# A change to a kernel

A Trainium2 kernel in raw Bass. Each change is traced through the code before it is run; then its result is given, and at the end why.

## The inputs

The reference program's inputs, by name, type and shape:

~~~text
L0_attn_x: float32 [16, 256, 128]
L0_attn_w_attn: float32 [128, 384]
L0_attn_b_attn: float32 [384]
L0_attn_w_proj: float32 [128, 128]
L0_attn_b_proj: float32 [128]
L0_ffn_router_w: float32 [128, 8]
L0_ffn_router_b: float32 [8]
L0_ffn_w1: float32 [8, 128, 1024]
L0_ffn_b1: float32 [8, 1024]
L0_ffn_w2: float32 [8, 512, 128]
L0_ffn_b2: float32 [8, 128]
L1_attn_Wq: float32 [128, 128]
L1_attn_Wk: float32 [128, 128]
L1_attn_Wv: float32 [128, 128]
L1_attn_Wo: float32 [128, 128]
L1_attn_gn_weight: float32 [128]
L1_attn_gn_bias: float32 [128]
L1_ffn_wqkv: float32 [2, 128, 1536]
L1_ffn_q_scale: float32 [2, 64]
L1_ffn_k_scale: float32 [2, 64]
L1_ffn_wo: float32 [2, 512, 128]
L1_ffn_ln_g: float32 [2, 128]
L1_ffn_ln_b: float32 [2, 128]
L1_ffn_w1: float32 [2, 128, 682]
L1_ffn_b1: float32 [2, 682]
L1_ffn_w2: float32 [2, 341, 128]
L1_ffn_b2: float32 [2, 128]
~~~

## The kernel

This version passes the check below. Parts that the changes do not touch are left out, as marked.

~~~python
import numpy as np
from contextlib import ExitStack
from dataclasses import dataclass
from typing import Callable
import concourse.bass as bass
from concourse import mybir
F32 = mybir.dt.float32
BF16 = mybir.dt.bfloat16
ACT = mybir.ActivationFunctionType
ALU = mybir.AluOpType
AX = mybir.AxisListType
P = 128
B, T = 16, 256
N = B * T
# ... lines 15 to 19 left out
LN_EXP = "natural_log_exp_and_others"
# ... lines 21 to 26 left out
def ds(start, size):
    return bass.ds(start, size)
# ... lines 29 to 35 left out
def stage_sems(nc, g, ctx, stage):
# ... lines 37 to 39 left out
    before = g.past_sems
    g.past, g.past_sems = own, sems
    def sem(name):
        sems.append(own.enter_context(nc.semaphore(f"{stage}{g.n}_{name}")))
        return sems[-1]
# ... lines 45 to 57 left out
def nothing(eng):
# ... lines 59 to 88 left out
def local_attention(nc, g, sem, room, layer, prev, load_table=True):
    U = B * CH
# ... lines 91 to 93 left out
    sq, t1, t2, tS, t3, lnn, rn, qk, v, hT = (room[x] for x in ("sq", "t1", "t2", "tS", "t3", "lnn", "rn", "qk", "v", "hT"))
    nm, ls, rl, pr, pt, oT = (room[x] for x in ("nm", "ls", "rl", "pr", "pt", "oT"))
    h_zero, h_low, h_ready, proj_ready, sq_ready = sem("h_zero"), sem("h_low"), sem("h_ready"), sem("proj_ready"), sem("sq_ready")
    shuffled, ts_ready, summed, ss_ready, ln_ready = sem("shuffled"), sem("ts_ready"), sem("summed"), sem("ss_ready"), sem("ln_ready")
# ... lines 98 to 100 left out
    mm = nc.tensor.matmul
# ... lines 102 to 228 left out
    def scalar(act):
        if load_table:
            act.preload_act_table_set(LN_EXP)
        def body(i):
            for s, b, k, j in steps(i):
                u = s - 3
                if runs(u, U):
# ... lines 236 to 238 left out
                    for h in range(2):
                        for t in range(2):
                            ins = act.activation(pr[:, (j - 3) % 2, h, t * P:(t + 1) * P], s_ps[h][:, t * P:(t + 1) * P], ACT.Exp,
                                                 bias=nm[:, (j - 3) % 2, h, t:t + 1], accum_out=ls[:, (j - 3) % 2, h, t:t + 1])
                    ins.then_inc(p_ready, 1)
                if runs(s, U):
# ... lines 245 to 247 left out
                    act.activation(sq[:, j % 2, :], qk_ps[:, :], ACT.Square).then_inc(sq_ready, 1)
                u = s - 4
                if runs(u, U):
# ... lines 251 to 253 left out
                    act.activation(pt[:, j % 2, 1, :], pt_ps[1][:, 0:T], ACT.Copy).then_inc(pt_high, 1)
                u = s - 1
                if runs(u, U):
# ... lines 257 to 262 left out
                    act.activation(v[WIN:P, c, 2, :], v_ps[WIN:P, 0:P], ACT.Copy).then_inc(v_ready, 1)
                u = s - 1
                if runs(u, U):
# ... lines 266 to 268 left out
                    act.activation(lnn[:, :], ss_ps[:, :], ACT.Ln, scale=float(2 ** 20), bias=g.tiny[:, 0:1]).then_inc(ln_ready, 1)
                    act.wait_ge(ln_ready, u + 1)
                    if at_least(u, 1):
                        act.wait_ge(qk_ready, u)
                    act.activation(rn[:, :], lnn[:, :], ACT.Exp, scale=-0.5, bias=g.tiny[:, 1:2]).then_inc(rn_ready, 1)
        rounds(act, 1, B // 2, 1, body)
    def vector(dve):
        def body(i):
            for s, b, k, j in steps(i):
                u = s - 2
                if runs(u, U):
# ... lines 280 to 283 left out
                    dve.scalar_tensor_tensor(qk[:, j % 2, :], rn[:, :], 1e12, t3[:, j % 2, :], ALU.min, ALU.mult).then_inc(qk_ready, 1)
# ... lines 285 to 296 left out
                if runs(s, U):
                    if at_least(s, 1):
                        dve.wait_ge(summed, s)
                    dve.wait_ge(sq_ready, s + 1)
# ... lines 301 to 303 left out
                if runs(u, U):
                    dve.wait_ge(s_ready, u + 1)
                    dve.tensor_reduce(nm[:, j % 2, :, :], g.bank_pair3[:, :, 0:BAND].rearrange("p h (t n) -> p h t n", t=2), AX.X, ALU.max, negate=True).then_inc(nm_ready, 1)
# ... lines 307 to 312 left out
                if j == 0 and runs(b - 2, B):
                    dve.wait_ge(wo_ready, CH * (b - 1))
                    z = tokens(g.z, b - 2)
                    dve.tensor_tensor(z, z_ps, z, ALU.add).then_inc(z_ready, 1)
        rounds(dve, 1, B // 2, 1, body)
    def there(eng, s):
        eng.wait_ge(z_ready, 2 * s + 2)
    def free(eng, bank):
        last = ((shuffled, U), (ln_ready, U), (o_ready, U), (p_ready, U), (p_ready, U), (pt_low, U), (pt_high, U), (z_ready, B))
        eng.wait_ge(*last[bank])
    return Stage(sync=nothing, tensor=tensor, scalar=scalar, vector=vector, gpsimd=gpsimd, there=there, free=free)
def pair_order(pos):
    quadrant, lane = pos // 32, pos % 32
    return 16 * quadrant + np.where(lane < 16, lane, LD // 2 + lane - 16)
def constants():
    f = {}
    eye = np.eye(P, dtype=np.float32)
    f["center"] = eye - np.float32(1 / P)
# ... lines 331 to 337 stand in the diff
    half = np.arange(0, LD, 2, dtype=np.float32)
    inv = (1.0 / np.float32(10000.0) ** (half / np.float32(LD))).astype(np.float32)
    ang = (pos[:, None] * inv[None]).astype(np.float32).astype(np.float64)
    base = ((half + 0.4 * LD) / (1.4 * LD)).astype(np.float64)
    power = (pos - T // 2) / float(WIN // 2)
    sc = base[None] ** power[:, None].astype(np.float64)
    dd = pair_order(ch % LD)
    e = dd % (LD // 2)
    sign = np.where(dd < LD // 2, -1.0, 1.0)[:, None]
    c, s, x = np.cos(ang)[:, e].T, np.sin(ang)[:, e].T * sign, sc[:, e].T
    f["l1_base"] = np.stack([np.concatenate([c * x * 8.0, c / x], 1), np.concatenate([s * x * 8.0, s / x], 1)], 1)
    d8 = ch % SD
    inv8 = (1.0 / np.float32(10000.0) ** (np.arange(0, SD, 2, dtype=np.float32) / np.float32(SD))).astype(np.float32)
    ang8 = (pos[:, None] * inv8[None]).astype(np.float32).astype(np.float64)
    c, s = np.cos(ang8)[:, d8 // 2].T, np.sin(ang8)[:, d8 // 2].T * np.where(d8 % 2 == 0, -1.0, 1.0)[:, None]
    r8 = SD ** -0.5
    f["l0_tab"] = np.stack([np.concatenate([c * r8, c], 1), np.concatenate([s * r8, s], 1)], 1)
    c, s = np.cos(ang8)[:, d8 % 4].T, np.sin(ang8)[:, d8 % 4].T * np.where(d8 < 4, -1.0, 1.0)[:, None]
    gam = 1.0 - 2.0 ** (-5.0 - (ch // SD)[:, None])
    up, down = gam ** pos[None].astype(np.float64) * r8, gam ** -pos[None].astype(np.float64)
# ... lines 358 to 371 stand in the diff
    q, n = np.arange(P)[:, None], np.arange(P)[None]
    own_first = np.where((q < WIN) & (n >= WIN), P + q - n, q - n)
    b["band_q"] = np.where((np.concatenate([q - n, own_first], 1) >= 0) & (np.concatenate([q - n, own_first], 1) <= WIN), 0, MASKED)
    f = {k: np.ascontiguousarray(v.reshape(P, -1), np.float32) for k, v in f.items()}
    b = {k: v.reshape(P, -1) for k, v in b.items()}
    return f, b
def layer_norm(nc, g, sem, room, src, dst, center, mean, shift=False, gain=None, bias=None, load=None, begin=None, prev=None, load_table=True):
    W = 2 * T
    U = N // W
    NB = 4
    LAG = 2
    sq, lnv, rstd = (room[x] for x in ("norm_sq", "norm_lnv", "norm_rstd"))
    h_zero, h_low, h_ready, c_ready, sq_ready = sem("h_zero"), sem("h_low"), sem("h_ready"), sem("c_ready"), sem("sq_ready")
    var_ready, ln_ready, r_ready, normed_ready, done = sem("var_ready"), sem("ln_ready"), sem("r_ready"), sem("normed_ready"), sem("done")
    cb, vb = g.bank[0:NB], g.bank[NB:2 * NB]
    loads, empty, arrived = begin if begin is not None else (None, None, None)
    def part(x, s):
        return x[:, s * W:(s + 1) * W]
# ... lines 390 to 410 left out
    def tensor(pe):
        for s in range(U + 1):
            if s < U:
# ... lines 414 to 422 left out
                if s >= NB:
                    pe.wait_ge(normed_ready, s - NB + 1)
                nc.tensor.matmul(cb[s % NB], center, part(dst if shift else src, s), start=True, stop=True).then_inc(c_ready, 1)
            u = s - 1
            if u >= 0:
                pe.wait_ge(sq_ready, u + 1)
                if u < NB and prev is not None:
                    prev.free(pe, NB + u)
                if u >= NB:
                    pe.wait_ge(ln_ready, u - NB + 1)
                nc.tensor.matmul(vb[u % NB], mean, sq[:, u % NB, :], start=True, stop=True).then_inc(var_ready, 1)
    def scalar(act):
        if load_table:
            act.preload_act_table_set(LN_EXP)
        for s in range(U + LAG):
            u = s - LAG
            if u >= 0:
                act.wait_ge(var_ready, u + 1)
                if u >= 2:
                    act.wait_ge(r_ready, u - 1)
                act.activation(lnv[:, u % 2, :], vb[u % NB], ACT.Ln, bias=g.tiny[:, 2:3]).then_inc(ln_ready, 1)
            if s < U:
                act.wait_ge(c_ready, s + 1)
                if s >= NB:
                    act.wait_ge(var_ready, s - NB + 1)
                act.activation(sq[:, s % NB, :], cb[s % NB], ACT.Square).then_inc(sq_ready, 1)
            if u >= 0:
                act.wait_ge(ln_ready, u + 1)
                if u >= NB:
                    act.wait_ge(normed_ready, u - NB + 1)
                act.activation(rstd[:, u % NB, :], lnv[:, u % 2, :], ACT.Exp, scale=-0.5).then_inc(r_ready, 1)
    def vector(dve):
        for u in range(U):
            dve.wait_ge(r_ready, u + 1)
            dve.tensor_tensor(part(dst, u), cb[u % NB], rstd[:, u % NB, :], ALU.mult).then_inc(normed_ready, 1)
            if gain is not None:
                dve.wait_ge(normed_ready, u + 1)
# ... lines 460 to 468 left out
def norm_room(ctx, nc, g):
    W = 2 * T
    shapes = dict(norm_sq=[P, 4, W], norm_lnv=[P, 2, W], norm_rstd=[P, 4, W])
    return {k: ctx.enter_context(nc.sbuf_tensor(f"{k}{g.n}", v, F32)) for k, v in shapes.items()}
def norm_alone(nc, g, src, dst, center, mean, gain=None, bias=None, begin=None, at_end=nothing):
    with ExitStack() as ctx:
        g.n += 1
        sem, past_sems = stage_sems(nc, g, ctx, "ln")
        norm = layer_norm(nc, g, sem, norm_room(ctx, nc, g), src, dst, center, mean, gain=gain, bias=bias, begin=begin)
        in_one_block(nc, past_sems, [norm])
def gated_ffn(nc, g, sem, room, layer, last, prev):
    W = 2 * T
    U = N // W
# ... lines 482 to 487 left out
    def part(x, s):
        return x[:, ds(s * W, W)] if not isinstance(s, int) else x[:, s * W:(s + 1) * W]
# ... lines 490 to 545 left out
        if bank in down_bank:
# ... lines 547 to 550 left out
def attended_layers(nc, g, late):
    W = 2 * T
    with ExitStack() as ctx:
        g.n += 1
        sem, past_sems = stage_sems(nc, g, ctx, "l1")
        def of(name):
            return lambda x: sem(f"{name}_{x}")
        def sb(name, shape):
            return ctx.enter_context(nc.sbuf_tensor(f"l1{g.n}_{name}", shape, F32))
# ... lines 560 to 562 left out
        room = {k: sb(k, v) for k, v in shapes.items()}
        at = 0
# ... lines 565 to 574 left out
def project_residual(nc, g, w, bias):
    W = 2 * T
    U = N // W
    with ExitStack() as ctx:
        g.n += 1
        sem, past_sems = stage_sems(nc, g, ctx, "pj")
        out_ready, x_ready = sem("out_ready"), sem("x_ready")
        block = ctx.enter_context(nc.Block())
        def part(x, s):
            return x[:, ds(s * W, W)] if not isinstance(s, int) else x[:, s * W:(s + 1) * W]
# ... lines 585 to 609 left out
TRI = 384
def small_head_softmax(nc, g, w, tab, bias):
    U = B * EACH
# ... lines 613 to 617 left out
    with ExitStack() as ctx:
        g.n += 1
        def sb(name, shape, dt=F32):
            return ctx.enter_context(nc.sbuf_tensor(f"ss{g.n}_{name}", shape, dt))
        sem, past_sems = stage_sems(nc, g, ctx, "ss")
        hT = sb("hT", [P, T])
        xb = sb("xb", [P, 2 * T])
        turn = sb("turn", [P, 2 * T])
# ... lines 626 to 633 left out
        t1, t2 = (g.z[:, 8 * TRI + n * 2 * T:8 * TRI + (n + 1) * 2 * T] for n in range(2))
# ... lines 635 to 639 left out
        mm = nc.tensor.matmul
# ... lines 641 to 646 left out
        def place(k, e, lag):
            n = (EACH * k + e - lag) % (2 * EACH)
            return n // EACH, n % EACH
# ... lines 650 to 721 left out
        def _(pool):
# ... lines 723 to 727 left out
            def total(b, k):
# ... lines 729 to 753 left out
        def _(act):
# ... lines 755 to 773 left out
            def body(i):
                for s, b, k, e in steps(i):
                    u = s - 1
                    if runs(u, U):
# ... lines 778 to 781 left out
                        for t, (c0, c1) in enumerate(((0, P), (P, TRI))):
                            for h in range(2):
                                ins = act.activation(pr[:, ee % SLOTS, h, c0:c1], s_ps[ee % 2][h][:, c0:c1], ACT.Exp,
                                                     bias=nm[:, ee % 2, t, h:h + 1], accum_out=ls[:, ee % 2, t, h:h + 1])
# ... lines 786 to 860 left out
def retention(nc, g, w, tab):
# ... lines 862 to 866 left out
    with ExitStack() as ctx:
        g.n += 1
        def sb(name, shape, dt=F32):
            return ctx.enter_context(nc.sbuf_tensor(f"re{g.n}_{name}", shape, dt))
        sem, past_sems = stage_sems(nc, g, ctx, "re")
        hT = sb("hT", [P, T])
        turn = sb("turn", [P, 2 * T])
# ... lines 874 to 880 left out
        t1 = sb("t1", [P, 2 * T])
# ... lines 882 to 887 left out
        mm = nc.tensor.matmul
# ... lines 889 to 963 left out
        def _(pool):
            def carry(b):
                if at_least(b, 1):
                    pool.wait_ge(vp_ready, b)
                pool.tensor_copy(hT[:, :], tokens(g.hn, b)).then_inc(h_ready, 1)
                pool.wait_ge(h_ready, b + 1)
            def rotate(b, k):
                pool.wait_ge(turned, b + 1)
                pool.tensor_tensor(t2[:, :], turn[:, :], tab[:, 1, :], ALU.mult).then_inc(t2_ready, 1)
# ... lines 973 to 975 left out
                pool.tensor_tensor(qk[:, k, :], t1[:, :], t2[:, :], ALU.add).then_inc(qk_ready, 1)
# ... lines 977 to 989 left out
        def _(act):
            def values(b, k):
# ... lines 992 to 998 left out
                act.activation(vn[:, :], v_ps[:, 0:P], ACT.Copy).then_inc(v_ready, 1)
            def keys(b, k, jj):
# ... lines 1001 to 1003 left out
                act.activation(kz[:, k, jj, :], qk[:, k, T:2 * T], ACT.Copy, scale=g.own8[:, jj:jj + 1]).then_inc(kz_ready, 1)
            def keys_by_token(b):
# ... lines 1006 to 1008 left out
                act.activation(kt[:, :], kt_ps, ACT.Copy).then_inc(kt_ready, 1)
            def body(i):
                for s, b, k, r in steps(i):
                    if r == 0:
                        if runs(b, B):
                            keys_by_token(b)
                        if runs(b - 1, B):
                            act.wait_ge(ol_ready, b)
                            act.activation(tokens(g.hn, b - 1), ol[1 - k][:, 0:T], ACT.Copy).then_inc(out_ready, 1)
# ... lines 1018 to 1028 left out
        def _(dve):
            def rotate(b):
# ... lines 1031 to 1034 left out
                dve.stream_shuffle(turn[:, :], head_ps, [lane ^ 4 for lane in range(32)]).then_inc(turned, 1)
            def state(b, k):
# ... lines 1037 to 1039 left out
                dve.scalar_tensor_tensor(st[:, k, :], st_ps, float(SD), g.head_mean, ALU.mult, ALU.mult).then_inc(st_ready, 1)
            def body(i):
                for s, b, k, r in steps(i):
                    if runs(b, B):
# ... lines 1044 to 1046 left out
                        for jl in range(2):
                            dve.tensor_tensor(pr[:, r, jl, :, :], g.bank_quad3[:, :, jl * T:(jl + 1) * T], g.tri_01.unsqueeze(1).to_broadcast([P, 4, T]), ALU.mult).then_inc(p_ready, 1)
                    if r == 0 and runs(b, B):
                        state(b, k)
                    if r == 1 and runs(b + 2, B):
                        rotate(b + 2)
            rotate(0)
            rotate(1)
# ... lines 1055 to 1149 stand in the diff
            link(dve.tensor_copy(ends[0][:, :], full[:, :]))
            e, k = 0, 1
            while k < EX:
                dve.tensor_copy(ends[1 - e][:, 0:k], ends[e][:, 0:k])
# ... lines 1154 to 1180 stand in the diff
    UP, DOWN = 2 * FH + 2 * WC, FH + P
    DEEP = 4
    with ExitStack() as ctx:
        g.n += 1
        def sb(name, shape, dt=F32):
            return ctx.enter_context(nc.sbuf_tensor(f"ex{g.n}_{name}", shape, dt))
        sem, past_sems = stage_sems(nc, g, ctx, "ex")
        xb = sb("xb", [P, DEEP, P + 1])
        ids = sb("ids", [P, BLOCKS], mybir.dt.uint32)
# ... lines 1190 to 1193 left out
        xb_ready = [sem(f"xb_ready{k}") for k in range(DEEP)]
# ... lines 1195 to 1197 left out
        xT_ps, xT_ready, up_staged, down_staged, g_ready, a_ready, sg_ready, y_ready, down_ready, out_ready, id_ready = (sem(x) for x in names)
        block = ctx.enter_context(nc.Block())
# ... lines 1200 to 1202 left out
        def scattered(u):
            k = u % DEEP
            return stored[k], 16 * (in_turn[k] * (turn - 1) + u // DEEP + 1)
        def expert_of(eng, u):
            return eng.value_load(g.block_expert[0:1, u:u + 1], min_val=0, max_val=EX - 1)
        @block.sync
        def _(sp):
            for s in range(BLOCKS):
# ... lines 1211 to 1217 stand in the diff
        def _(pool):
            for s in range(BLOCKS + 4):
                if s < BLOCKS:
                    e = expert_of(pool, s)
                    if s >= 2:
                        pool.wait_ge(y_ready, s - 1)
                    pool.tensor_copy(w_up[s % 2], g.l0_w1[:, ds(e * UP, UP)]).then_inc(up_staged, 1)
                    pool.wait_ge(up_staged, s + 1)
                u = s - 4
                if u >= 0:
                    pool.wait_ge(id_ready, u + 1)
                    pool.wait_ge(out_ready, u + 1)
                    pool.indirect_dma_start(out=g.token_y, out_offset=bass.IndirectOffsetOnAxis(ap=ids[:, u:u + 1], axis=0),
                                            in_=out[:, u % DEEP, :], in_offset=None).then_inc(stored[u % DEEP], 16)
# ... lines 1232 to 1234 left out
        def _(pe):
            mm = nc.tensor.matmul
# ... lines 1237 to 1241 left out
            for s in range(BLOCKS + 2):
                if s < BLOCKS:
                    pe.wait_ge(xb_ready[s % DEEP], 16 * (s // DEEP + 1))
                    if s >= 1:
                        pe.wait_ge(xT_ready, s)
                    nc.tensor.transpose(g.bank[0][:, 0:P], xb[:, s % DEEP, 0:P], g.ident32).then_inc(xT_ps, 1)
# ... lines 1248 to 1267 left out
        def _(act):
            for s in range(BLOCKS + 1):
                if s < BLOCKS:
# ... lines 1271 to 1273 left out
                    act.activation(xT[:, s % 2, :], g.bank[0][:, 0:P], ACT.Copy).then_inc(xT_ready, 1)
                u, m = s - 1, (s - 1) % 2
                if u >= 0:
# ... lines 1277 to 1279 left out
                    for c in range(WC):
                        at = 2 * FH + WC + c
# ... lines 1282 to 1284 left out
        def _(dve):
            for s in range(BLOCKS + 3):
                u, m = s - 3, (s - 3) % 2
                if u >= 0:
                    dve.wait_ge(down_ready, u + 1)
                    if u >= DEEP:
                        dve.wait_ge(*scattered(u - DEEP))
                    dve.tensor_tensor(out[:, u % DEEP, :], down_ps[m][:, 0:P], w_down[m][:, FH:DOWN], ALU.add).then_inc(out_ready, 1)
                u, m = s - 1, (s - 1) % 2
                if 0 <= u < BLOCKS:
# ... lines 1295 to 1297 left out
                    dve.tensor_copy(w_down[m], g.l0_w2[:, ds(e * DOWN, DOWN)]).then_inc(down_staged, 1)
# ... lines 1299 to 1304 left out
                if s < BLOCKS:
                    dve.wait_ge(xb_ready[s % DEEP], 16 * (s // DEEP + 1))
                    dve.tensor_copy(ids[:, s:s + 1], xb[:, s % DEEP, P:P + 1].bitcast(mybir.dt.uint32)).then_inc(id_ready, 1)
def collect(nc, g, turn):
    with ExitStack() as ctx:
        g.n += 1
        yt = g.z[:, :].rearrange("p (t c) -> p t c", t=TILES)
        sem, past_sems = stage_sems(nc, g, ctx, "co")
        turned, x_ready = sem("turned"), sem("x_ready")
# ... lines 1314 to 1321 left out
        def _(pe):
            for q in range(TILES // 4):
                pe.wait_ge(g.fetched[q], 16 * turn)
# ... lines 1325 to 1330 left out
        def _(dve):
            for q in range(TILES // 4):
                dve.wait_ge(turned, q + 1)
                x = g.x[:, q * 4 * P:(q + 1) * 4 * P]
                dve.scalar_tensor_tensor(x, g.bank[q % 2], 0.5, x, ALU.mult, ALU.add).then_inc(x_ready, 1)
EARLY = ("l0_w1", "l0_w2")
LATE = ("l1_w", "l1_wo", "l1_w1", "l1_w2")
WEIGHTS = dict(router_w=EX, router_b=EX, l0_w1=EX * (2 * FH + 2 * FH // P), l0_w2=EX * (FH + P),
               l0_w=3 * P, l0_qkv_b=3, l0_wp=P, l0_bp=1, r1_w=3 * P, r1_wo=P, r1_gain=1, r1_bias=1,
               l1_w=2 * 3 * CH * P, l1_wo=2 * CH * P, l1_s=2 * 4, l1_gain=2, l1_bias=2, l1_w1=2 * 2 * HID, l1_b1=2 * 6, l1_w2=2 * 3 * P, l1_b2=2)
def split_columns(t, sizes):
    out, at = {}, 0
    for name, n in sizes.items():
        out[name] = t[:, at:at + n]
        at += n
# ... lines 1346 to 1352 stand in the diff
    f, b = ({k: v.shape[1] for k, v in c.items()} for c in (f, b))
    with ExitStack() as ctx:
        def sb(name, shape, dt=F32):
            return ctx.enter_context(nc.sbuf_tensor(name, shape, dt))
        cf, cb, wt = sb("cf", [P, sum(f.values())]), sb("cb", [P, sum(b.values())], BF16), sb("wt", [P, sum(sizes(COMMON).values())])
        n_early, n_late = (sum(sizes(x).values()) for x in (EARLY, LATE))
        big = sb("big", [P, max(n_early, n_late)])
        c32, c16 = split_columns(cf, f), split_columns(cb, b)
        w = {**split_columns(wt, sizes(COMMON)), **split_columns(big, sizes(EARLY)), **split_columns(big, sizes(LATE))}
        g = Shared()
        g.center = c32["center"]
        g.mean = c32["mean"]
        g.head64 = c32["head64"]
        g.ones = c32["ones"]
        g.tiny = c32["tiny"]
        g.l1_base = c32["l1_base"]
        g.l0_tab = c32["l0_tab"]
# ... lines 1370 to 1376 stand in the diff
        g.own8 = c32["own8"]
        g.row_of = c32["row_of"]
        g.spare = c32["spare"]
        g.block_of = c32["block_of"]
        g.ident = c16["ident"]
        g.tri_q = c16["tri_q"]
        g.band_q = c16["band_q"]
        g.router_w = w["router_w"]
        g.router_b = w["router_b"]
# ... lines 1386 to 1402 left out
        g.l1_w2 = w["l1_w2"]
        g.l1_b2 = w["l1_b2"]
        psum = ctx.enter_context(nc.psum_tensor("psum", [P, 8, 512], F32))
        g.bank = [psum[:, k, :] for k in range(8)]
        g.bank_pair2, g.bank_pair3, g.bank_pair4 = (psum[:, k:k + 2, :] for k in range(2, 5))
# ... lines 1408 to 1413 stand in the diff
        g.l1_wqkv = [g.l1_w[:, l * 3 * CH * P:(l + 1) * 3 * CH * P].rearrange("p (n c k) -> p n c k", n=3, c=CH) for l in range(2)]
        g.l1_wo = [g.l1_wo[:, l * CH * P:(l + 1) * CH * P].rearrange("p (c k) -> p c k", c=CH) for l in range(2)]
        g.l1_tab = [tabs[:, l].rearrange("p a q n -> p a (q n)") for l in range(2)]
        g.l1_w1 = [g.l1_w1[:, l * 2 * HID:(l + 1) * 2 * HID] for l in range(2)]
# ... lines 1418 to 1432 stand in the diff
                sp.dma_start(g.x[:, q * N // 4:(q + 1) * N // 4], x_in[:, q * N // 4:(q + 1) * N // 4]).then_inc(x_there[q], 16)
# ... lines 1434 to 1454 stand in the diff
            if s % 2 == 0:
                pe.wait_ge(x_there[s // 2], 16)
        def scaled_tabs(dve):
            for l in range(2):
                for a in range(2):
                    for q in range(2):
                        n = l * 4 + a * 2 + q
                        ins = dve.tensor_scalar(tabs[:, l, a, q, :], base[:, a, q * T:(q + 1) * T], g.l1_s[:, n:n + 1], None, ALU.mult)
            ins.then_inc(g.tabled, 1)
        g.scaled_tabs = scaled_tabs
        g.sent = ctx.enter_context(nc.semaphore("sent"))
        g.scattered = [ctx.enter_context(nc.semaphore(f"scattered{k}")) for k in range(4)]
        g.fetched = [ctx.enter_context(nc.semaphore(f"fetched{q}")) for q in range(TILES // 4)]
# ... lines 1468 to 1477 stand in the diff
            norm_alone(nc, g, g.x, g.hn, g.center, g.mean)
            small_head_softmax(nc, g, g.l0_w.rearrange("p (n c) -> p n c", n=3), l0_tab, g.l0_qkv_b)
            project_residual(nc, g, g.l0_wp, g.l0_bp)
        def l1_ffn():
            late = (big[:, 0:n_late], late_in, g.late_loaded) if not g.late_there else None
            g.late_there = True
            attended_layers(nc, g, late)
        def l1_attn():
            norm_alone(nc, g, g.x, g.hn, g.center, g.mean)
            retention(nc, g, g.r1_w.rearrange("p (n c) -> p n c", n=3), r1_tab)
            norm_alone(nc, g, g.hn, g.hn, g.head_center, g.head_mean, gain=g.r1_gain, bias=g.r1_bias)
# ... lines 1489 to 1493 left out
        stored = ctx.enter_context(nc.semaphore("out_stored"))
# ... lines 1495 to 1501 left out
def lay_out(x):
# ... lines 1503 to 1511 left out
    ch = np.arange(P)
# ... lines 1513 to 1531 left out
        wl.append(np.stack([m.reshape(P, CH, P) for m in (q[:, turned], k[:, turned], v)], 1).reshape(P, -1))
        for order in (own, other):
# ... lines 1534 to 1563 left out
~~~

## The check

Each version is built for the chip and then run in the instruction-level simulator with its race detector on. The run must end, and the outputs must be finite and agree with the reference within bounds. A version can fail by a data race, a semaphore race, a deadlock, NaN or inf, wrong values, a read of memory that it has not written, or a refusal by the build. The simulator fills memory that was never written with NaN and refuses most reads of bytes that still belong to an earlier tile.

## Change 1, to the kernel above

~~~diff
--- before.py
+++ after.py
@@ -331,7 +331,6 @@
     f["mean"] = np.full((P, P), 1 / P, np.float32)
     ch = np.arange(P)
     f["tiny"] = np.tile(np.array([1e-18, 10 * np.log(2.0), EPS, 0], np.float32), (P, 1))
-    f["spare"] = N + np.arange(P)[:, None] * BLOCKS + np.arange(BLOCKS)[None]
     f["head64"] = (ch[:, None] // LD == ch[None] // LD).astype(np.float32)
     f["ones"] = np.ones((P, P), np.float32)
     pos = np.arange(T, dtype=np.float32)
@@ -358,14 +357,17 @@
     f["r1_tab"] = np.stack([np.concatenate([c * up, c * down], 1), np.concatenate([s * up, s * down], 1)], 1)
     f["head_center"] = eye - (ch[:, None] // SD == ch[None] // SD) / SD
     f["head_mean"] = (ch[:, None] // SD == ch[None] // SD) / SD
-    f["before"] = (ch[:, None] < ch[None]).astype(np.float32)
     b = {}
+    b["before"] = (ch[:, None] < ch[None]).astype(np.float32)
+    b["ones16"] = np.ones((P, P), np.float32)
     b["ident"] = eye
     f["ident32"] = eye
     seen = np.triu(np.ones((P, P)))
     f["tri_01"] = np.concatenate([seen, seen], 1)
     f["own8"] = (ch[:, None] % 32 // SD == np.arange(4)[None]).astype(np.float32)
     b["tri_q"] = (1 - seen.T) * MASKED
+    f["spare"] = N + np.arange(EX + 1)[None] * P + np.arange(P)[:, None]
+    f["region"] = np.tile(np.arange(EX) * (REGION // P), (P, 1))
     f["row_of"] = np.arange(P)[:, None] * TILES + np.arange(TILES)[None]
     f["down8"] = np.tile(8.0 - np.arange(8), (P, 1))
     f["block_of"] = np.tile(np.arange(BLOCKS), (P, 1))
@@ -1055,95 +1057,191 @@
             rounds(dve, 1, B // 2 - 1, 2, body)
 EX, FH = 8, 512
 TILES = N // P
+REGION = N + P
 BLOCKS = TILES + EX - 1
-def route(nc, g, turn):
+def norm_and_route(nc, g, turn, begin=None):
+    W = 2 * T
+    U = N // W
+    PER = W // P
+    NB = 3
+    GROUPS = ((0, 1), (1, 2), (2, 4), (4, 6), (6, 8))
+    ends_with = {u1 - 1: n for n, (u0, u1) in enumerate(GROUPS)}
+    MOST = PER * max(u1 - u0 for u0, u1 in GROUPS)
+    I32 = mybir.dt.int32
+    loads, spare_rows, arrived, rest_there = begin if begin is not None else (None, None, None, nothing)
     with ExitStack() as ctx:
         g.n += 1
         def sb(name, shape, dt=F32):
             return ctx.enter_context(nc.sbuf_tensor(f"ro{g.n}_{name}", shape, dt))
         sem, past_sems = stage_sems(nc, g, ctx, "ro")
-        I32 = mybir.dt.int32
-        logit = sb("logit", [P, TILES, EX])
-        score = sb("score", [P, TILES, EX])
-        onehot = sb("onehot", [P, TILES, EX])
-        run = [sb(f"run{k}", [P, TILES, EX]) for k in range(2)]
-        top = sb("top", [P, TILES])
-        top2 = sb("top2", [P, TILES])
-        full = sb("full", [P, EX])
-        full_i = sb("full_i", [P, EX], I32)
+        room = norm_room(ctx, nc, g)
+        sq, lnv, rstd = (room[x] for x in ("norm_sq", "norm_lnv", "norm_rstd"))
+        logit, score = sb("logit", [P, MOST, EX]), sb("score", [P, MOST, EX])
+        top, top2 = sb("top", [P, MOST]), sb("top2", [P, MOST])
+        onehot = sb("onehot", [P, TILES, EX], BF16)
+        count = sb("count", [P, MOST, EX])
+        taken = sb("taken", [P, len(GROUPS) + 1, EX])
+        added = sb("added", [P, EX])
+        total = sb("total", [P, MOST, EX])
+        pos = sb("pos", [P, MOST])
+        full, full_i = sb("full", [P, EX]), sb("full_i", [P, EX], I32)
         ends = [sb(f"ends{k}", [P, EX]) for k in range(2)]
-        first = sb("first", [P, EX])
-        total = sb("total", [P, TILES, EX])
-        pos = sb("pos", [P, TILES])
-        owner = sb("owner", [P, BLOCKS, EX])
-        owned = sb("owned", [P, BLOCKS])
+        owner, owned, row = sb("owner", [P, BLOCKS, EX]), sb("owned", [P, BLOCKS]), sb("row", [P, BLOCKS])
+        stop = sb("stop", [P, EX], I32)
         xt = sb("xt", [P, TILES, P + 1])
-        logits_ready, onehot_ready, counts_ready, xt_ps, xt_ready, place_ready, step = (sem(x) for x in (
-            "logits_ready", "onehot_ready", "counts_ready", "xt_ps", "xt_ready", "place_ready", "step"))
-        id_ready = sem("id_ready")
+        names = ("c_ready", "sq_ready", "var_ready", "ln_ready", "r_ready", "normed_ready", "xt_ps", "xt_ready", "logits_ready", "logged",
+                 "onehot_ready", "taken_ready", "rank_ready", "rank_read", "place_ready", "stop_ps", "stop_ready", "id_ready", "step")
+        (c_ready, sq_ready, var_ready, ln_ready, r_ready, normed_ready, xt_ps, xt_ready, logits_ready, logged,
+         onehot_ready, taken_ready, rank_ready, rank_read, place_ready, stop_ps, stop_ready, id_ready, step) = (sem(x) for x in names)
         block = ctx.enter_context(nc.Block())
-        lg_ps = g.bank[0][:, 0:TILES * EX].rearrange("p (t e) -> p t e", e=EX)
-        pre_ps = g.bank[1][:, 0:TILES * EX].rearrange("p (t e) -> p t e", e=EX)
-        cnt_ps = g.bank[2][:, 0:TILES * EX].rearrange("p (t e) -> p t e", e=EX)
+        cb, vb = g.bank[0:NB], g.bank[NB:NB + 2]
+        lg_ps, rank_ps = (g.bank[k][:, 0:MOST * EX].rearrange("p (t e) -> p t e", e=EX) for k in (5, 6))
+        xt_bank = g.bank[7]
+        def part(x, s):
+            return x[:, s * W:(s + 1) * W]
         @block.sync
         def _(sp):
+            if begin is not None:
+                loads(sp)
             set_back(sp, past_sems)
+            sp.wait_ge(stop_ready, 1)
+            for e in range(EX):
+                at = sp.value_load(stop[0:1, e:e + 1], min_val=0, max_val=EX * REGION)
+                sp.dma_start(g.sorted_x[ds(at, P), :], g.spare_rows[:, e, :]).then_inc(g.spared, 16)
+            sp.wait_ge(g.spared, 16 * (EX * turn + 1))
             if turn == 1:
                 sp.wait_ge(g.early_there, 16)
                 sp.wait_ge(g.tabled, 1)
         @block.tensor
         def _(pe):
-            for t in range(TILES):
-                ins = nc.tensor.matmul(lg_ps[:, t, :], g.hn[:, t * P:(t + 1) * P], g.router_w, start=(t == 0), stop=(t == TILES - 1), skip_group_check=True)
-            ins.then_inc(logits_ready, 1)
-            def turn_tokens(q):
-                if q >= 4:
-                    pe.wait_ge(xt_ready, q - 3)
-                for k in range(4):
-                    t = 4 * q + k
-                    ins = nc.tensor.transpose(g.bank[3 + q % 4][:, k * P:(k + 1) * P], g.hn[:, t * P:(t + 1) * P], g.ident32)
-                ins.then_inc(xt_ps, 1)
-            for q in range(4):
-                turn_tokens(q)
-            pe.wait_ge(onehot_ready, 1)
-            nc.tensor.matmul(g.bank[1][:, 0:TILES * EX], g.before, onehot[:, :, :].rearrange("p t e -> p (t e)"), start=True, stop=True)
-            nc.tensor.matmul(g.bank[2][:, 0:TILES * EX], g.ones, onehot[:, :, :].rearrange("p t e -> p (t e)"), start=True, stop=True).then_inc(counts_ready, 1)
-            for q in range(4, TILES // 4):
-                turn_tokens(q)
+            mm = nc.tensor.matmul
+            for s in range(U + 5):
+                if s < U:
+                    if begin is not None:
+                        arrived(pe, s)
+                    if s >= NB:
+                        pe.wait_ge(normed_ready, s - NB + 1)
+                    mm(cb[s % NB], g.center, part(g.x, s), start=True, stop=True).then_inc(c_ready, 1)
+                u = s - 1
+                if 0 <= u < U:
+                    pe.wait_ge(sq_ready, u + 1)
+                    if u >= 2:
+                        pe.wait_ge(ln_ready, u - 1)
+                    mm(vb[u % 2], g.mean, sq[:, u % 4, :], start=True, stop=True).then_inc(var_ready, 1)
+                n = ends_with.get(s - 4)
+                if n is not None:
+                    t0, t1 = (PER * u for u in GROUPS[n])
+                    k = t1 - t0
+                    pe.wait_ge(onehot_ready, n + 1)
+                    if n >= 1:
+                        pe.wait_ge(taken_ready, n)
+                        pe.wait_ge(rank_read, n)
+                    mm(rank_ps[:, 0:k, :], g.ones, taken[:, n, :].unsqueeze(1).to_broadcast([P, k, EX]), start=True, stop=False, skip_group_check=True)
+                    mm(rank_ps[:, 0:k, :], g.before, onehot[:, t0:t1, :], start=False, stop=False, skip_group_check=True)
+                    for d in range(1, k):
+                        ins = mm(rank_ps[:, d:k, :], g.ones16, onehot[:, t0:t1 - d, :], start=False, stop=(d == k - 1), skip_group_check=True)
+                    ins.then_inc(rank_ready, 1)
+                u = s - 3
+                if 0 <= u < U:
+                    if u == 0:
+                        rest_there(pe)
+                    pe.wait_ge(normed_ready, u + 1)
+                    if u >= 1:
+                        pe.wait_ge(xt_ready, u)
+                    for k in range(PER):
+                        t = PER * u + k
+                        ins = nc.tensor.transpose(xt_bank[:, k * P:(k + 1) * P], g.hn[:, t * P:(t + 1) * P], g.ident32)
+                    ins.then_inc(xt_ps, 1)
+                    n = [m for m, (u0, u1) in enumerate(GROUPS) if u0 <= u < u1][0]
+                    if n >= 1 and u == GROUPS[n][0]:
+                        pe.wait_ge(logged, n)
+                    for k in range(PER):
+                        t = PER * u + k
+                        at = t - PER * GROUPS[n][0]
+                        ins = mm(lg_ps[:, at, :], g.hn[:, t * P:(t + 1) * P], g.router_w, start=True, stop=True, skip_group_check=True)
+                    ins.then_inc(logits_ready, 1)
+            pe.wait_ge(taken_ready, len(GROUPS))
+            pe.wait_ge(rank_read, len(GROUPS))
+            mm(rank_ps[:, 0, :], g.ones, taken[:, len(GROUPS), :], start=True, stop=True, skip_group_check=True).then_inc(stop_ps, 1)
         @block.scalar
         def _(act):
-            for q in range(TILES // 4):
-                act.wait_ge(xt_ps, q + 1)
-                act.activation(xt[:, 4 * q:4 * q + 4, 0:P], g.bank[3 + q % 4].rearrange("p (t c) -> p t c", t=4), ACT.Copy).then_inc(xt_ready, 1)
+            act.preload_act_table_set(LN_EXP)
+            for s in range(U + 4):
+                u = s - 4
+                if u >= 0:
+                    act.wait_ge(xt_ps, u + 1)
+                    act.activation(xt[:, PER * u:PER * (u + 1), 0:P], xt_bank.rearrange("p (t c) -> p t c", t=PER), ACT.Copy).then_inc(xt_ready, 1)
+                u = s - 2
+                if 0 <= u < U:
+                    act.wait_ge(var_ready, u + 1)
+                    if u >= 2:
+                        act.wait_ge(r_ready, u - 1)
+                    act.activation(lnv[:, u % 2, :], vb[u % 2], ACT.Ln, bias=g.tiny[:, 2:3]).then_inc(ln_ready, 1)
+                if s < U:
+                    act.wait_ge(c_ready, s + 1)
+                    if s >= 4:
+                        act.wait_ge(var_ready, s - 3)
+                    act.activation(sq[:, s % 4, :], cb[s % NB], ACT.Square).then_inc(sq_ready, 1)
+                if 0 <= u < U:
+                    act.wait_ge(ln_ready, u + 1)
+                    if u >= 4:
+                        act.wait_ge(normed_ready, u - 3)
+                    act.activation(rstd[:, u % 4, :], lnv[:, u % 2, :], ACT.Exp, scale=-0.5).then_inc(r_ready, 1)
         @block.vector
         def _(dve):
-            count = [0]
+            links = [0]
             def link(ins):
-                count[0] += 1
+                links[0] += 1
                 ins.then_inc(step, 1)
-                dve.wait_ge(step, count[0])
-            each = lambda x, n=TILES: x.unsqueeze(1).to_broadcast([P, n, EX])
-            one = lambda x, n=TILES: x.unsqueeze(2).to_broadcast([P, n, EX])
-            dve.tensor_copy(xt[:, :, P].bitcast(mybir.dt.uint32), g.row_of).then_inc(id_ready, 1)
-            if turn == 1:
-                g.scaled_tabs(dve)
-            dve.wait_ge(logits_ready, 1)
-            link(dve.tensor_tensor(logit[:, :, :], lg_ps, each(g.router_b), ALU.add))
-            link(dve.reduce_max(top[:, :], logit[:, :, :], AX.X))
-            link(dve.tensor_tensor(score[:, :, :], logit[:, :, :], one(top[:, :]), ALU.is_equal))
-            link(dve.tensor_tensor(score[:, :, :], score[:, :, :], each(g.down8), ALU.mult))
-            link(dve.reduce_max(top2[:, :], score[:, :, :], AX.X))
-            dve.tensor_tensor(onehot[:, :, :], score[:, :, :], one(top2[:, :]), ALU.is_equal).then_inc(onehot_ready, 1)
-            dve.wait_ge(counts_ready, 1)
-            link(dve.tensor_copy(run[0][:, :, :], cnt_ps))
-            cur = 0
-            k = 1
-            while k < TILES:
-                dve.tensor_copy(run[1 - cur][:, 0:k, :], run[cur][:, 0:k, :])
-                link(dve.tensor_tensor(run[1 - cur][:, k:, :], run[cur][:, k:, :], run[cur][:, 0:TILES - k, :], ALU.add))
-                cur, k = 1 - cur, 2 * k
-            inc = run[cur]
-            link(dve.tensor_scalar(full[:, :], inc[:, TILES - 1, :], float(P - 1), None, ALU.add))
+                dve.wait_ge(step, links[0])
+            def choose(n):
+                u0, u1 = GROUPS[n]
+                t0, t1 = PER * u0, PER * u1
+                k = t1 - t0
+                each = lambda x: x.unsqueeze(1).to_broadcast([P, k, EX])
+                one = lambda x: x.unsqueeze(2).to_broadcast([P, k, EX])
+                lg, sc = logit[:, 0:k, :], score[:, 0:k, :]
+                dve.wait_ge(logits_ready, u1)
+                dve.tensor_tensor(lg, lg_ps[:, 0:k, :], each(g.router_b), ALU.add).then_inc(logged, 1)
+                dve.wait_ge(logged, n + 1)
+                link(dve.reduce_max(top[:, 0:k], lg, AX.X))
+                link(dve.tensor_tensor(sc, lg, one(top[:, 0:k]), ALU.is_equal))
+                link(dve.tensor_tensor(sc, sc, each(g.down8), ALU.mult))
+                link(dve.reduce_max(top2[:, 0:k], sc, AX.X))
+                dve.tensor_tensor(onehot[:, t0:t1, :], sc, one(top2[:, 0:k]), ALU.is_equal).then_inc(onehot_ready, 1)
+                link(dve.tensor_tensor(count[:, 0:k, :], sc, one(top2[:, 0:k]), ALU.is_equal))
+                link(dve.reduce_sum(added[:, :], count[:, 0:k, :].rearrange("p t e -> p e t"), AX.X))
+                dve.tensor_tensor(taken[:, n + 1, :], taken[:, n, :], added[:, :], ALU.add).then_inc(taken_ready, 1)
+                dve.wait_ge(taken_ready, n + 1)
+            def place(n):
+                t0, t1 = (PER * u for u in GROUPS[n])
+                k = t1 - t0
+                dve.wait_ge(rank_ready, n + 1)
+                dve.wait_ge(onehot_ready, n + 1)
+                dve.tensor_tensor(total[:, 0:k, :], rank_ps[:, 0:k, :], onehot[:, t0:t1, :], ALU.mult).then_inc(rank_read, 1)
+                dve.wait_ge(rank_read, n + 1)
+                link(dve.reduce_sum(pos[:, 0:k], total[:, 0:k, :], AX.X))
+                dve.tensor_copy(g.place[:, t0:t1], pos[:, 0:k]).then_inc(place_ready, 1)
+                dve.wait_ge(place_ready, n + 1)
+            for s in range(U + 5):
+                u = s - 2
+                if 0 <= u < U:
+                    dve.wait_ge(r_ready, u + 1)
+                    dve.tensor_tensor(part(g.hn, u), cb[u % NB], rstd[:, u % 4, :], ALU.mult).then_inc(normed_ready, 1)
+                if s == 2:
+                    rest_there(dve)
+                    dve.tensor_copy(xt[:, :, P].bitcast(mybir.dt.uint32), g.row_of).then_inc(id_ready, 1)
+                    link(dve.tensor_copy(taken[:, 0, :], g.region))
+                if ends_with.get(s - 4) is not None:
+                    place(ends_with[s - 4])
+                if ends_with.get(s - 3) is not None:
+                    choose(ends_with[s - 3])
+            each = lambda x: x.unsqueeze(1).to_broadcast([P, BLOCKS, EX])
+            one = lambda x: x.unsqueeze(2).to_broadcast([P, BLOCKS, EX])
+            dve.wait_ge(stop_ps, 1)
+            dve.tensor_copy(stop[:, :], rank_ps[:, 0, :]).then_inc(stop_ready, 1)
+            link(dve.scalar_tensor_tensor(full[:, :], g.region, -float(P), rank_ps[:, 0, :], ALU.mult, ALU.add))
+            link(dve.tensor_scalar(full[:, :], full[:, :], float(P - 1), None, ALU.add))
             link(dve.tensor_copy(full_i[:, :], full[:, :]))
             link(dve.tensor_scalar(full_i[:, :], full_i[:, :], 7, None, ALU.arith_shift_right))
             link(dve.tensor_copy(full[:, :], full_i[:, :]))
@@ -1154,27 +1252,29 @@
                 link(dve.tensor_tensor(ends[1 - e][:, k:], ends[e][:, k:], ends[e][:, 0:EX - k], ALU.add))
                 e, k = 1 - e, 2 * k
             end = ends[e]
-            link(dve.tensor_tensor(first[:, :], end[:, :], full[:, :], ALU.subtract))
-            link(dve.tensor_scalar(first[:, :], first[:, :], float(P), None, ALU.mult))
-            link(dve.tensor_tensor(total[:, :, :], pre_ps, inc[:, :, :], ALU.add))
-            link(dve.tensor_tensor(total[:, :, :], total[:, :, :], each(first[:, :]), ALU.add))
-            link(dve.tensor_tensor(total[:, :, :], total[:, :, :], cnt_ps, ALU.subtract))
-            link(dve.tensor_tensor(total[:, :, :], total[:, :, :], onehot[:, :, :], ALU.mult))
-            link(dve.reduce_sum(pos[:, :], total[:, :, :], AX.X))
-            dve.tensor_copy(g.place[:, :], pos[:, :])
-            link(dve.tensor_tensor(owner[:, :, :], one(g.block_of, BLOCKS), each(end[:, :], BLOCKS), ALU.is_ge))
+            link(dve.tensor_tensor(owner[:, :, :], one(g.block_of), each(end[:, :]), ALU.is_ge))
             link(dve.reduce_sum(owned[:, :], owner[:, :, :], AX.X))
             link(dve.tensor_scalar(owned[:, :], owned[:, :], float(EX - 1), None, ALU.min))
-            dve.tensor_copy(g.block_expert[:, :], owned[:, :]).then_inc(place_ready, 1)
+            dve.tensor_copy(g.block_expert[:, :], owned[:, :])
+            link(dve.tensor_scalar(full[:, :], full[:, :], -1.0, float(REGION // P), ALU.mult, ALU.add))
+            link(dve.tensor_tensor(owner[:, :, :], owner[:, :, :], each(full[:, :]), ALU.mult))
+            link(dve.reduce_sum(row[:, :], owner[:, :, :], AX.X))
+            link(dve.tensor_tensor(row[:, :], row[:, :], g.block_of, ALU.add))
+            link(dve.tensor_scalar(row[:, :], row[:, :], float(EX * REGION // P), float(P), ALU.min, ALU.mult))
+            link(dve.tensor_copy(g.block_row[:, :], row[:, :]))
+            if turn == 1:
+                g.scaled_tabs(dve)
         @block.gpsimd
         def _(pool):
-            pool.wait_ge(place_ready, 1)
+            if begin is not None:
+                spare_rows(pool)
             pool.wait_ge(id_ready, 1)
-            pool.wait_ge(g.cleared, 64)
-            for t in range(TILES):
-                pool.wait_ge(xt_ready, t // 4 + 1)
-                pool.indirect_dma_start(out=g.sorted_x, out_offset=bass.IndirectOffsetOnAxis(ap=g.place[:, t:t + 1], axis=0),
-                                        in_=xt[:, t, :], in_offset=None).then_inc(g.sent, 16)
+            for n, (u0, u1) in enumerate(GROUPS):
+                pool.wait_ge(place_ready, n + 1)
+                for t in range(PER * u0, PER * u1):
+                    pool.wait_ge(xt_ready, t // PER + 1)
+                    pool.indirect_dma_start(out=g.sorted_x, out_offset=bass.IndirectOffsetOnAxis(ap=g.place[:, t:t + 1], axis=0),
+                                            in_=xt[:, t, :], in_offset=None).then_inc(g.sent, 16)
             pool.wait_ge(g.sent, 16 * TILES * turn)
 def experts(nc, g, turn):
     WC = FH // P
@@ -1211,7 +1311,8 @@
                 if s >= DEEP:
                     sp.wait_ge(xT_ps, s - DEEP + 1)
                     sp.wait_ge(id_ready, s - DEEP + 1)
-                sp.dma_start(xb[:, s % DEEP, :], g.sorted_x[s * P:(s + 1) * P, :]).then_inc(xb_ready[s % DEEP], 16)
+                at = sp.value_load(g.block_row[0:1, s:s + 1], min_val=0, max_val=EX * REGION)
+                sp.dma_start(xb[:, s % DEEP, :], g.sorted_x[ds(at, P), :]).then_inc(xb_ready[s % DEEP], 16)
                 if s == DEEP - 1:
                     set_back(sp, past_sems)
         @block.gpsimd
@@ -1346,7 +1447,7 @@
     return out
 def sizes(names):
     return {k: WEIGHTS[k] for k in names}
-FIRST = ("center", "mean", "tiny", "spare")
+FIRST = ("center", "mean", "tiny")
 COMMON = tuple(k for k in WEIGHTS if k not in EARLY + LATE)
 def program(nc, x_in, common_in, early_in, late_in, const_in, const16_in, x_out, phases=None):
     f, b = constants()
@@ -1370,7 +1471,8 @@
         g.r1_tab = c32["r1_tab"]
         g.head_center = c32["head_center"]
         g.head_mean = c32["head_mean"]
-        g.before = c32["before"]
+        g.before, g.ones16 = c16["before"], c16["ones16"]
+        g.region = c32["region"]
         g.ident32 = c32["ident32"]
         g.tri_01 = c32["tri_01"]
         g.down8 = c32["down8"]
@@ -1408,6 +1510,7 @@
         g.bank_quad3 = psum[:, 3:7, :]
         g.x, g.z, g.hn = sb("x", [P, N]), sb("z", [P, N]), sb("hn", [P, N])
         g.place, g.block_expert = sb("place", [P, TILES], mybir.dt.uint32), sb("block_expert", [P, BLOCKS], mybir.dt.int32)
+        g.block_row, g.spare_rows = sb("block_row", [P, BLOCKS], mybir.dt.int32), sb("spare_rows", [P, EX + 1, P + 1])
         tabs = sb("tabs", [P, 2, 2, 2, 2 * T // 2])
         l0_tab, r1_tab, base = (x.rearrange("p (a n) -> p a n", a=2) for x in (g.l0_tab, g.r1_tab, g.l1_base))
         g.big_rest = big[:, n_late:]
@@ -1418,15 +1521,13 @@
         g.l1_b1 = [g.l1_b1[:, l * 6:(l + 1) * 6] for l in range(2)]
         g.l1_w2 = [g.l1_w2[:, l * 3 * P:(l + 1) * 3 * P].rearrange("p (c k) -> p c k", c=3) for l in range(2)]
         g.l1_b2 = [g.l1_b2[:, l:l + 1] for l in range(2)]
-        g.sorted = [nc.dram_tensor(f"sorted{k}", (BLOCKS * P, P + 1), F32, kind="Internal").ap() for k in range(2)]
-        g.token_y = nc.dram_tensor("token_y", (N + BLOCKS * P, P), F32, kind="Internal").ap()
-        g.cleared = ctx.enter_context(nc.semaphore("cleared"))
-        FULL = N // (P + 1) * (P + 1)
+        g.sorted_x = nc.dram_tensor("sorted_x", (EX * REGION + P, P + 1), F32, kind="Internal").ap()
+        g.token_y = nc.dram_tensor("token_y", (N + (EX + 1) * P, P), F32, kind="Internal").ap()
+        g.spared = ctx.enter_context(nc.semaphore("spared"))
         HEAD = sum(f[k] for k in FIRST)
         head_there, loaded, zeroed, named = (ctx.enter_context(nc.semaphore(x)) for x in ("head_there", "loaded", "zeroed", "named"))
         x_there = [ctx.enter_context(nc.semaphore(f"x_there{q}")) for q in range(4)]
         g.early_there, g.tabled = (ctx.enter_context(nc.semaphore(x)) for x in ("early_there", "tabled"))
-        rest = sb("rest", [P, BLOCKS * (P + 1) - FULL])
         def first_loads(sp):
             sp.dma_start(cf[:, 0:HEAD], const_in[:, 0:HEAD]).then_inc(head_there, 16)
             for q in range(4):
@@ -1434,21 +1535,17 @@
             sp.dma_start(wt[:, :], common_in).then_inc(loaded, 16)
             sp.dma_start(cf[:, HEAD:], const_in[:, HEAD:]).then_inc(loaded, 16)
             sp.dma_start(cb[:, :], const16_in).then_inc(loaded, 16)
+            sp.dma_start(big[:, 0:n_early], early_in).then_inc(g.early_there, 16)
             sp.wait_ge(named, 1)
-            for x in g.sorted:
-                flat = x.rearrange("(p n) c -> p (n c)", p=P)
-                sp.dma_start(flat[:, 0:FULL], g.z[:, 0:FULL]).then_inc(g.cleared, 16)
-                sp.dma_start(flat[:, FULL:], rest[:, :]).then_inc(g.cleared, 16)
-            sp.dma_start(big[:, 0:n_early], early_in).then_inc(g.early_there, 16)
-            sp.wait_ge(loaded, 48)
-        def empty_rows(pool):
-            pool.memset(g.z[:, 0:FULL], 0.0)
-            pool.memset(rest[:, :], 0.0).then_inc(zeroed, 1)
+            sp.dma_start(g.sorted_x[EX * REGION:, :], g.spare_rows[:, EX, :]).then_inc(g.spared, 16)
+        def spare_rows(pool):
+            pool.memset(g.spare_rows[:, :, :], 0.0).then_inc(zeroed, 1)
             pool.wait_ge(zeroed, 1)
-            pool.wait_ge(head_there, 16)
-            column = lambda x: x.rearrange("p (r c) -> p r c", c=P + 1)[:, :, P].bitcast(mybir.dt.uint32)
-            pool.tensor_copy(column(g.z[:, 0:FULL]), g.spare[:, 0:FULL // (P + 1)])
-            pool.tensor_copy(column(rest[:, :]), g.spare[:, FULL // (P + 1):]).then_inc(named, 1)
+            pool.wait_ge(loaded, 48)
+            pool.tensor_copy(g.spare_rows[:, :, P].bitcast(mybir.dt.uint32), g.spare).then_inc(named, 1)
+            pool.wait_ge(named, 1)
+        def rest_there(eng):
+            eng.wait_ge(loaded, 48)
         def arrived(pe, s):
             if s == 0:
                 pe.wait_ge(head_there, 16)
@@ -1468,10 +1565,8 @@
         g.moe_turns = 0
         g.late_there, g.late_loaded = False, ctx.enter_context(nc.semaphore("late_loaded"))
         def moe():
-            g.sorted_x = g.sorted[g.moe_turns]
             g.moe_turns += 1
-            norm_alone(nc, g, g.x, g.hn, g.center, g.mean, begin=(first_loads, empty_rows, arrived) if g.moe_turns == 1 else None)
-            route(nc, g, g.moe_turns)
+            norm_and_route(nc, g, g.moe_turns, begin=(first_loads, spare_rows, arrived, rest_there) if g.moe_turns == 1 else None)
             experts(nc, g, g.moe_turns)
             collect(nc, g, g.moe_turns)
         def l0_attn():
~~~

### Trace

1. The diff, hunk by hunk.
- Constants: `spare` changes from N + p*BLOCKS + b to nine columns, N + e*P + p. `before` moves to bf16. `ones16` and `region` are new.
- `norm_and_route` replaces `norm_alone` plus `route`. Banks: 0-2 center, 3-4 variance, 5 logits, 6 rank, 7 transposes. There are 19 semaphores.
- The DVE tail drops the doubling over tiles and adds `stop`, `row` and `g.block_row`. The scatter goes per group.
- `experts` loads at a register row, `g.block_row`.
- `FIRST` loses `spare`.
- DRAM: one `sorted_x` of EX*REGION+P rows, and `token_y` of N+9*P rows. `cleared` and `rest` go; `spared` and `spare_rows` come.
- `moe` calls the merged stage.

2. Are the constants in place before their first read? `FIRST` is center, mean, tiny, and f's first keys are now exactly those, so HEAD covers them. PE waits `head_there` through `arrived`. ACT reads `g.tiny` only after `var_ready`, which follows that wait. PE reaches `ident32`, `router_w`, `before` and `ones16` after `rest_there(pe)` at u=0 (s=3); the first rank group is at s=4. DVE reads `row_of`, `region`, `router_b` and `down8` after `rest_there(dve)` at s=2. Pool waits `loaded` 48 before `g.spare`. Every new read is covered.

3. Norm buffers, W=512, U=8. Center s=3 reuses bank 0 after `normed_ready` 1; that normalisation followed `r_ready` 1, hence the square of 0. Variance u=2 reuses bank 3 after `ln_ready` 1. Square s=4 reuses sq[0] after `var_ready` 1. Exp u=4 reuses rstd[0] after `normed_ready` 1. Ln u=2 waits `r_ready` 1 for lnv[0]. At u=7 the same offsets hold.

4. Can the four lags form a cycle? PE s=3: center 3 (normed 1 from DVE s=2), variance 2, transpose 0, logits 0. DVE s=3: normalise 1, then `choose(0)` on `logits_ready` 1. PE s=4: `normed_ready` 2, posted before `choose(0)`, then rank 0 on `onehot_ready` 1, then transpose 1 on `xt_ready` 1, which ACT posts at the head of its s=4 from `xt_ps` 1. DVE s=4: `r_ready` 3 from ACT s=4, whose Square needs `c_ready` 5, issued at the head of PE s=4; then `place(0)` and `choose(1)`. Middle: group 2 ends at u=3, choose at s=6, rank at PE s=7, place at DVE s=7. Last: group 4 ends at 7, choose at s=10, rank and place at s=11, inside U+5=13. ACT's transpose copy for u=7 is at s=11, inside U+4. Each wait points to an earlier position, so there is no cycle.

5. Banks 5 to 7. Logits of group n wait `logged` n, posted by the only reader of bank 5. Rank n waits `rank_read` n. Transposes wait `xt_ready` u. Each logits matmul starts its own group; the Trainium skill's PSUM page says `first_mm` clears the bank's bits, not data, and nothing accumulates there, so earlier columns survive. In bank 6 only the first matmul of a group has start, over all k columns, and the rest add. No two engines share a bank unguarded.

6. Is the rank right? `taken[0]` is 33e in each partition; the ones-sum over 128 gives 4224e = e*REGION. `before` adds earlier partitions of the same tile. `ones16` with d=1..k-1 adds every earlier tile in the group; k is 4 or 8, so the loop always runs. `taken[n]` carries earlier groups. 0/1 in bf16 is exact, and sums stay below 33792. PE reads `taken[0]` after `onehot_ready` 1, behind the `link` that completed it. `place` multiplies by onehot and sums, giving one row per token.

7. The tail. full = rank - 128*33e is the count; +127 and the shift by 7 give blocks. owner = (b >= end). row = b + sum over finished experts of (33 - blocks), which is 33x plus the block within expert x. Unused blocks reach at least 264, are clipped to 264, then times 128 = 33792 = EX*REGION. The tensor has 33920 rows, so `ds(at, P)` stays inside. Stop is at most 4224e+4096, leaving 128 rows in the region.

8. Is every row that `experts` reads written? A last partial block ends at most 127 rows past stop, and the spare DMA writes 128 from stop. SP waits `spared` at 16*9 on turn 1 and 16*17 on turn 2, both full totals. Rows from 33792 come from `first_loads` after `named` and persist to turn 2. Pool waits `sent` for all tiles. Turn 2 reuses `sorted_x`, whose turn 1 loads were consumed by PE behind `xb_ready`.

9. Spare DMAs on SP against scatters on Pool: nothing orders them now that the `cleared` wait is gone. Do the bytes meet? Scatters land below stop of each expert; spares from stop to stop+127, still inside the region. Disjoint rows, so they conflict only if the detector took an indirect destination as the whole tensor; Pool's own 32 scatters were already in flight together in the passing code.

10. Duplicate names. Every unused block loads the same 128 rows, ids N+8*P+p. With sum of ceil(n/128) between 32 and 39, a few of 39 blocks are usually unused. Their scatters into `token_y` use `stored[u % DEEP]` and only blocks four or more apart are ordered, through `dve.wait_ge(*scattered(u - DEEP))`. So two neighbouring unused blocks write identical DRAM rows unordered; formerly each row had its own name. The values are equal (same zero input, expert clamped to 7), and those rows lie past N, outside every token's row. The DMA page of the Trainium skill says nothing orders DMAs across the 16 engines. This is a real overlapping write; whether it is reported depends on how scatter rows are tracked in DRAM.

11. Remaining places. `spare_rows` is memset, `zeroed` waited, the column written, `named` waited by SP before the DMA. SP issues all three `loaded` DMAs before waiting `named`, so Pool's wait is fed. `scaled_tabs` moves to the DVE end of turn 1 and SP waits `tabled` after it. `block_expert` loses its increment, but later linked DVE work and the block end follow it. `place` uses one PSUM operand. The stage holds about 40 KiB beside roughly 140 KiB resident, below 208.

12. Weighing. Synchronisation, arithmetic and row coverage close. The riskiest new access is the shared spare row in `token_y` (step 10), with the SP/Pool overlap on `sorted_x` second; the latter closes by disjoint rows, the former only by harmless equal values in rows no token owns. A pass is the likelier forecast, with a DRAM data race as the main alternative.

Verdict before the run: it passes the check (chance of passing: 63 in 100).

### Result

The version failed with a data race.

~~~text
RaceCondition: Single-core race (core 0)
WRITE(token_y) without proper synchronization with prior op WRITE(token_y) that updates scattered0 to 160, but this WRITE only waited on scattered0 >= 144. Both are SDMA packets (numbered per (queue, engine) ring, over the whole run, in the order their producers registered them): prior is packet #68 on SWDGE queue 0 (qPoolDynamic) engine 0; current is packet #69 on SWDGE queue 0 (qPoolDynamic) engine 0: same ring (engine 0), but no packet from #68 up to (not including) #69 carries DMB or WB, and a bit on the later packet itself orders nothing before it. Remedy: DMB or WB on the earlier packet  [cut]
Prior Instruction I-2323 :  PL DMACopy out=[dt.float32@token_y_set:[[128, 5248], [1, 128]]] in=[dt.float32@ex2_out_set:[[512, 128], [1, 128]], dt.uint32@ex2_ids_set+36:[[39, 128], [1, 1]], R[Pool_last_index_2321]] queue=qPoolDynamic mode=Copy oob_is_err=True cce_op=AluOpType.bypass single_packet=False ant_dge_precooked=False  update:S[scattered0]+=16
Current Instruction I-2328 :  PL DMACopy out=[dt.float32@token_y_set:[[128, 5248], [1, 128]]] in=[dt.float32@ex2_out_set+128:[[512, 128], [1, 128]], dt.uint32@ex2_ids_set+37:[[39, 128], [1, 1]], R[Pool_last_index_2326]] queue=qPoolDynamic mode=Copy oob_is_err=True cce_op=AluOpType.bypass single_packet=False ant_dge_precooked=False  update:S[scattered1]+=16
~~~

## Trying a fix

Step 10 found it. I-2323 stores block 36 (`ids` offset 36, `scattered0` to 160); I-2328 stores block 37 (offset 37), ordered only behind 144, block 32. The remedy is cut off. Unused blocks need distinct names; their unclipped rows, 264 to 270, already differ.

~~~diff
--- before.py
+++ after.py
@@ -367,5 +367,5 @@
     f["own8"] = (ch[:, None] % 32 // SD == np.arange(4)[None]).astype(np.float32)
     b["tri_q"] = (1 - seen.T) * MASKED
-    f["spare"] = N + np.arange(EX + 1)[None] * P + np.arange(P)[:, None]
+    f["spare"] = N + np.arange(2 * EX - 1)[None] * P + np.arange(P)[:, None]
     f["region"] = np.tile(np.arange(EX) * (REGION // P), (P, 1))
     f["row_of"] = np.arange(P)[:, None] * TILES + np.arange(TILES)[None]
@@ -1261,5 +1261,5 @@
             link(dve.reduce_sum(row[:, :], owner[:, :, :], AX.X))
             link(dve.tensor_tensor(row[:, :], row[:, :], g.block_of, ALU.add))
-            link(dve.tensor_scalar(row[:, :], row[:, :], float(EX * REGION // P), float(P), ALU.min, ALU.mult))
+            link(dve.tensor_scalar(row[:, :], row[:, :], float(EX * REGION // P + EX - 2), float(P), ALU.min, ALU.mult))
             link(dve.tensor_copy(g.block_row[:, :], row[:, :]))
             if turn == 1:
@@ -1312,5 +1312,5 @@
                     sp.wait_ge(xT_ps, s - DEEP + 1)
                     sp.wait_ge(id_ready, s - DEEP + 1)
-                at = sp.value_load(g.block_row[0:1, s:s + 1], min_val=0, max_val=EX * REGION)
+                at = sp.value_load(g.block_row[0:1, s:s + 1], min_val=0, max_val=EX * REGION + (EX - 2) * P)
                 sp.dma_start(xb[:, s % DEEP, :], g.sorted_x[ds(at, P), :]).then_inc(xb_ready[s % DEEP], 16)
                 if s == DEEP - 1:
@@ -1511,5 +1511,6 @@
         g.x, g.z, g.hn = sb("x", [P, N]), sb("z", [P, N]), sb("hn", [P, N])
         g.place, g.block_expert = sb("place", [P, TILES], mybir.dt.uint32), sb("block_expert", [P, BLOCKS], mybir.dt.int32)
-        g.block_row, g.spare_rows = sb("block_row", [P, BLOCKS], mybir.dt.int32), sb("spare_rows", [P, EX + 1, P + 1])
+        g.block_row, g.spare_rows = sb("block_row", [P, BLOCKS], mybir.dt.int32), sb("spare_rows", [P, EX, P + 1])
+        unused = g.z[:, 0:(EX - 1) * (P + 1)].rearrange("p (r c) -> p r c", c=P + 1)
         tabs = sb("tabs", [P, 2, 2, 2, 2 * T // 2])
         l0_tab, r1_tab, base = (x.rearrange("p (a n) -> p a n", a=2) for x in (g.l0_tab, g.r1_tab, g.l1_base))
@@ -1522,6 +1523,6 @@
         g.l1_w2 = [g.l1_w2[:, l * 3 * P:(l + 1) * 3 * P].rearrange("p (c k) -> p c k", c=3) for l in range(2)]
         g.l1_b2 = [g.l1_b2[:, l:l + 1] for l in range(2)]
-        g.sorted_x = nc.dram_tensor("sorted_x", (EX * REGION + P, P + 1), F32, kind="Internal").ap()
-        g.token_y = nc.dram_tensor("token_y", (N + (EX + 1) * P, P), F32, kind="Internal").ap()
+        g.sorted_x = nc.dram_tensor("sorted_x", (EX * REGION + (EX - 1) * P, P + 1), F32, kind="Internal").ap()
+        g.token_y = nc.dram_tensor("token_y", (N + (2 * EX - 1) * P, P), F32, kind="Internal").ap()
         g.spared = ctx.enter_context(nc.semaphore("spared"))
         HEAD = sum(f[k] for k in FIRST)
@@ -1537,12 +1538,14 @@
             sp.dma_start(cb[:, :], const16_in).then_inc(loaded, 16)
             sp.dma_start(big[:, 0:n_early], early_in).then_inc(g.early_there, 16)
-            sp.wait_ge(named, 1)
-            sp.dma_start(g.sorted_x[EX * REGION:, :], g.spare_rows[:, EX, :]).then_inc(g.spared, 16)
+            sp.wait_ge(named, 2)
+            sp.dma_start(g.sorted_x[EX * REGION:, :].rearrange("(p r) c -> p r c", p=P), unused).then_inc(g.spared, 16)
         def spare_rows(pool):
             pool.memset(g.spare_rows[:, :, :], 0.0).then_inc(zeroed, 1)
-            pool.wait_ge(zeroed, 1)
+            pool.memset(g.z[:, 0:(EX - 1) * (P + 1)], 0.0).then_inc(zeroed, 1)
+            pool.wait_ge(zeroed, 2)
             pool.wait_ge(loaded, 48)
-            pool.tensor_copy(g.spare_rows[:, :, P].bitcast(mybir.dt.uint32), g.spare).then_inc(named, 1)
-            pool.wait_ge(named, 1)
+            pool.tensor_copy(g.spare_rows[:, :, P].bitcast(mybir.dt.uint32), g.spare[:, 0:EX]).then_inc(named, 1)
+            pool.tensor_copy(unused[:, :, P].bitcast(mybir.dt.uint32), g.spare[:, EX:]).then_inc(named, 1)
+            pool.wait_ge(named, 2)
         def rest_there(eng):
             eng.wait_ge(loaded, 48)
~~~

At most 39 - 32 = 7 blocks are unused; each now loads its own 128 rows with its own names. The largest row start, 270 * 128 = 34560, plus 128 meets the new 34688 rows. `g.z` holds the source only until SP's full `spared` wait, so SBUF does not grow. `spared` counts stay the same. A fault in turn 2, hidden so far, is the main risk; a pass is likely. Chance of passing: 80 in 100.

The patched version passed the check.

The run confirms the shared names as the fault: with distinct rows for the unused blocks, both turns pass. The patch cures it and adds no wait between scatters, nor the DMB or WB on the earlier packet that the printed part of the remedy names. It gives up the single shared block, for larger DRAM tensors and 903 columns (seven rows of 129) borrowed from `g.z`. The raised `ALU.min` bound, the count of two on `zeroed` and on `named`, and behaviour on a chip (the patched version was not run there) are not proven separately.

## Why change 1 failed

The rule that decides the case is in the message, and the DMA page of the Trainium skill agrees: a write after an earlier write is not ordered, even within one ring, so, without DMB or WB on the earlier packet, two writers of one row race when nothing between them, such as a semaphore wait, orders them. Before the change the blocks of one turn needed no such wait for their spare rows, because `spare` as N + p*BLOCKS + b gave each spare row its own name.

On a chip (not run) likely only the checker objects: both blocks carry zero inputs and the clamped expert 7, so they write equal values to rows past N.

The trace in hindsight. Step 10 reached the fault: "two neighbouring unused blocks write identical DRAM rows unordered". Step 12 kept a DRAM data race as the main alternative, yet said that synchronisation closes, which is false, and let the pair close "by harmless equal values in rows no token owns". A race is two unordered accesses to the same bytes, at least one a write, whatever the values, and The check lists a data race as a failure in itself.

Step 10 also left open how scatter rows are tracked, though step 9 had already leaned on the 32 scatters in flight together in the passing code. With rows tracked, the accesses of step 9 are disjoint and the overlap that step 10 describes is reported.

The second suspicion, spare DMAs on SP beside scatters on Pool, remains in the patched version, so the check does not object to it.

To carry over. When a change makes several writers share a row, as padding blocks folded onto the same spare rows do, look for two DMA writes of that row that nothing orders. Equal values or an unread row do not make them ordered for the race detector.
